# A change to a kernel

A Trainium2 kernel in raw Bass. Each change is traced through the code before it is run; then its result is given, and at the end why.

## The inputs

From the reference program:

~~~python
kernel_name = 'mk_conv_preact_d2_conv_nchw512_r2_31fa46'
~~~

The reference program's inputs, by name, type and shape:

~~~text
x: float32 [8, 256, 32, 32]
L0_conv_w_sta: float32 [128, 256, 1, 1]
L0_conv_b_sta: float32 [128]
L0_conv_w_cv1: float32 [256, 512, 1, 1]
L0_conv_b_cv1: float32 [256]
L0_conv_w_cv2: float32 [256, 512, 1, 1]
L0_conv_b_cv2: float32 [256]
L0_conv_w_cvend: float32 [256, 512, 1, 1]
L0_conv_b_cvend: float32 [256]
L0_conv_w_dwh: float32 [512, 1, 1, 3]
L0_conv_b_dwh: float32 [512]
L0_conv_w_dwv: float32 [512, 1, 3, 1]
L0_conv_b_dwv: float32 [512]
L0_conv_w_ddwh: float32 [512, 1, 1, 3]
L0_conv_b_ddwh: float32 [512]
L0_conv_w_ddwv: float32 [512, 1, 3, 1]
L0_conv_b_ddwv: float32 [512]
L0_conv_w_c1: float32 [512, 512, 1, 1]
L0_conv_b_c1: float32 [512]
L1_conv_w1: float32 [256, 256]
L1_conv_w2: float32 [256, 256]
~~~

## The kernel

This version passes the check below. Parts that the changes do not touch are left out, as marked.

~~~python
# ... lines 1 to 3 stand in the diff
F32 = mybir.dt.float32
F32R = mybir.dt.float32r
# ... lines 6 to 12 stand in the diff
CT = C // P
H = W = 32
N = H * W
HALF = 512
C4 = 512
KT = C4 // P
LEVELS = 3
# ... lines 20 to 31 stand in the diff
        self.sem, self.per, self.credit = sem, per, credit
    def at(self, image, k):
        return image * self.per + k + self.credit
class Steps:
    def __init__(self, eng, counted, image, k=0):
        self.eng, self.counted, self.image, self.k = eng, counted, image, k
    def did(self, ins):
        self.k += 1
        ins.then_inc(self.counted.sem, 1)
    def wait(self):
        self.eng.wait_ge(self.counted.sem, self.counted.at(self.image, self.k))
MIX = 8
def wait(eng, sig, image, k):
    eng.wait_ge(sig.sem, sig.at(image, k))
def image2d(ap):
    return ap.rearrange("p (h w) -> p h w", w=W)
class Chain:
    def __init__(self, ctx, nc):
        def sb(name, shape):
            return ctx.enter_context(nc.sbuf_tensor(name, shape, F32))
# ... lines 52 to 54 left out
        self.wide = sb("wide", [P, LEVELS + 1, N])
        self.pairs = sb("pairs", [P, H, WP])
        self.tall = sb("tall", [P, H + 4, W])
        self.work_a = sb("work_a", [P, (H + 2) * W])
        self.work_b = sb("work_b", [P, N])
        self.loaded = counted("loaded", 16)
        self.zeroed = counted("zeroed", LEVELS)
        self.done = counted("done", MIX * LEVELS)
        self.summed = counted("summed", 6 * LEVELS)
        self.turned = counted("turned", LEVELS)
# ... lines 65 to 67 left out
        self.borders = ctx.enter_context(nc.semaphore("chain_borders"))
        self.gate = ctx.enter_context(nc.semaphore("chain_gate"))
        self.n_borders = 2 + 2
    def borrow(self, ctx):
        def sb(name, shape):
            return ctx.enter_context(self.nc.sbuf_tensor(name, shape, F32))
        self.zero = sb("zero", [P, H, WP])
        self.tall_sum = sb("tall_sum", [P, H + 4, W])
        self.sum_a = sb("sum_a", [P, (H + 2) * W])
        self.sum_b = sb("sum_b", [P, H, W])
# ... lines 78 to 85 left out
    def zero_first(self, act):
        wait(act, self.loaded, 0, 16)
        self.zero_level(0)
    def zero_next(self, act, level):
        wait(act, self.done, 0, MIX * level)
        act.sem_inc(self.gate, 1)
        self.zero_level(level)
    def zero_level(self, level):
        self.nc.scalar.copy(self.zero[:, :, 2:2 + W], self.inner(level)).then_inc(self.zeroed.sem, 1)
    def turned_hi(self, act, i, level, slot, hi):
        wait(act, self.turned, i, level + 1)
        self.nc.scalar.copy(hi, slot).then_inc(self.hi_done.sem, 1)
# ... lines 98 to 116 stand in the diff
        own.did(self.nc.gpsimd.tensor_tensor(out, in0, in1, ALU.add))
    def sum_rows(self):
        return self.sum_a[:, :].rearrange("p (h w) -> p h w", w=W)
    def maxima(self, dve, i, level, *steps):
        src, pairs, tall = self.inner(level), self.pairs, self.tall
        m4, four = image2d(self.work_b[:, :]), image2d(self.work_a[:, 0:N])
        mv = self.work_a[:, :].rearrange("p (h w) -> p h w", w=W)
        for step in steps or range(MIX - 1):
            own = Steps(dve, self.done, i, MIX * level + step)
            if step == 0:
                wait(dve, self.loaded, i, 16)
# ... lines 128 to 140 left out
    def row_maxima(self, dve, i, level):
        self.maxima(dve, i, level, *range(4))
    def column_maxima(self, dve, i, level):
        self.maxima(dve, i, level, *range(4, MIX - 1))
    def larger(self, own, out, in0, in1, first=False):
# ... lines 146 to 148 left out
    def mixture(self, dve, i, level, sums):
        own = Steps(dve, self.done, i, MIX * level + MIX - 1)
# ... lines 151 to 154 left out
    def mixture_of_sums(self, dve, level):
        wait(dve, self.summed, 0, 6 * (level + 1))
        self.mixture(dve, 0, level, self.sum_b[:, :, :])
# ... lines 158 to 160 left out
class Pooled:
    ORDER = (0, 2, 1, 3)
    def __init__(self, ctx, nc, levels, chain):
        self.nc, self.chain = nc, chain
        self.second = ctx.enter_context(nc.sbuf_tensor("pooled", [P, N], F32))
        self.shared = ctx.enter_context(nc.sbuf_tensor("q_all", [P, KT, N], F32R))
# ... lines 167 to 173 stand in the diff
    def load_second(self, sp, i):
        sp.dma_start(self.second[:, :], self.levels[i, :, 2]).then_inc(self.second_in.sem, 16)
    def load_others(self, sp, i):
        sp.dma_start(self.shared[:, 2:4].bitcast(F32), self.levels[i, :, 1:LEVELS + 1:2]).then_inc(self.others_in.sem, 16)
    def hi(self, k):
        return {0: self.other[:, 2], 1: self.shared[:, 0], 2: self.other[:, 0], 3: self.shared[:, 1]}[k]
    def lo(self, k):
        return {0: self.other[:, 3], 1: self.shared[:, 2], 2: self.other[:, 1], 3: self.shared[:, 3]}[k]
    def raw(self, k):
        if k == 0:
            return self.chain.inner(0)
        return image2d(self.second[:, :] if k == 2 else self.lo(k).bitcast(F32))
    def split_hi(self, act, i, n):
        k = self.ORDER[n]
        wait(act, {0: self.chain.loaded, 2: self.second_in}.get(k, self.others_in), i, 16)
        self.nc.scalar.copy(image2d(self.hi(k)), self.raw(k)).then_inc(self.hi_done.sem, 1)
    def split_lo(self, dve, i, n):
        k = self.ORDER[n]
# ... lines 192 to 213 stand in the diff
        spread = sb("spread", [P, B * CT])
        rstd = sb("rstd", [P, B * CT])
        shift = sb("shift", [P, B * CT])
        ps = ctx.enter_context(nc.psum_tensor("ps_a", [P, 2, N], F32))
# ... lines 218 to 224 stand in the diff
        dev_done = sem("a_dev_done")
        var_done = sem("a_var_done")
        eps_done = sem("a_eps_done")
# ... lines 228 to 230 left out
        split_done, low_done = sem("a_split_done"), sem("a_low_done")
        xn_done = sem("a_xn_done")
        sta_done = sem("a_sta_done")
        stem_done = sem("a_stem_done")
        max_done = sem("a_max_done")
        box_ready = sem("a_box_ready")
        stored = pooled.stored
        block = ctx.enter_context(nc.Block())
        x_v = x.rearrange("b (t p) h w -> b p t (h w)", p=P)
        group = B // 2
        def of_group(g):
            return slice(g * group * CT, (g + 1) * group * CT)
        def rows(k):
            return w[k].rearrange("(t p) o -> p t o", p=P)
        @block.sync
        def _(sp):
# ... lines 247 to 266 stand in the diff
                     (keep["columns"][:, :], w["columns"]), (keep["ident"][:, :], consts["ident"])]
            for dst, src in loads:
                act.dma_start(dst, src).then_inc(sta_in, 16)
# ... lines 270 to 293 stand in the diff
                pe.wait_ge(mv_done, (g + 1) * group * CT)
                nc.tensor.matmul(ps_mean[:, of_group(g)], keep["group"][:, :], mv[:, of_group(g), 0],
                                 start=True, stop=True).then_inc(mean_done, 1)
                pe.wait_ge(dev_done, 3 * (g + 1))
                nc.tensor.matmul(ps_var[:, of_group(g)], keep["group"][:, :], spread[:, of_group(g)],
                                 start=True, stop=True).then_inc(var_done, 1)
            def convolve(n, u):
                pe.wait_ge(xn_done, CT * n + CT)
                pe.wait_ge(stem_done, n + 1)
                for h in range(2):
                    for k in range(CT):
                        last = nc.tensor.matmul(ps[:, u, h * HALF:(h + 1) * HALF], w_sta[:, k, :],
# ... lines 306 to 318 left out
        def _(pool):
            nc.gpsimd.memset(keep["minus_half"][:, :], -0.5).then_inc(rstd_done, 1)
            chain.set_sum_borders()
            pool.wait_ge(rstd_done, 1)
            def inverse_deviations(g):
                pool.wait_ge(eps_done, g + 1)
                nc.gpsimd.tensor_tensor(rstd[:, of_group(g)], spread[:, of_group(g)], keep["minus_half"][:, of_group(g)],
                                        ALU.pow).then_inc(rstd_done, 1)
# ... lines 327 to 338 stand in the diff
            def take_stats(i):
                dve.wait_ge(x_in[i], 16)
                for t in range(CT):
                    for h in range(2):
                        nc.vector.bn_stats(stats[:, i, t, h, :], x_all[:, i, t, h * HALF:(h + 1) * HALF]).then_inc(stats_done, 1)
            def deviations(g):
                part = of_group(g)
                dve.wait_ge(stats_done, (g + 1) * group * CT * 2)
# ... lines 347 to 357 left out
                nc.vector.tensor_scalar(spread[:, part], ps_var[:, part], 1e-5, None, ALU.add).then_inc(eps_done, 1)
            def shifts(g):
                part = of_group(g)
                dve.wait_ge(rstd_done, g + 2)
                nc.vector.scalar_tensor_tensor(shift[:, part], ps_mean[:, part], -1.0, rstd[:, part], ALU.mult, ALU.mult).then_inc(shift_done, 1)
                dve.wait_ge(shift_done, g + 1)
            def normalise(n):
                u = n % 2
                dve.wait_ge(sta_done, n + 1)
                for t in range(CT):
                    at = n * CT + t
                    nc.vector.tensor_scalar(xn[:, u, t], x_all[:, n, t], rstd[:, at:at + 1], shift[:, at:at + 1],
# ... lines 370 to 376 stand in the diff
            deviations(0)
            take_stats(group)
            shifts(0)
            normalise(0)
            normalise(1)
            for i in range(group + 1, B):
                take_stats(i)
                if i - group + 1 < group:
                    normalise(i - group + 1)
            deviations(1)
            maximum(0)
# ... lines 388 to 400 stand in the diff
    for part in (hi, lo):
        if part is lo:
            pe.wait_ge(*lo_ready)
        for k in range(N // P):
            first, end = max(rows * k - 2, 0), min(rows * k + rows + 2, H)
            for b in range(first // bank, (end - 1) // bank + 1):
                r0, r1 = max(first, b * bank), min(end, (b + 1) * bank)
                c0 = (r0 - (rows * k - 2)) * W
                last = nc.tensor.matmul(out[:, r0 * W:r1 * W], part[:, k * P:(k + 1) * P],
                                        box[:, c0:c0 + (r1 - r0) * W], start=(b not in started),
# ... lines 411 to 643 stand in the diff
    keep = {k: ctx.enter_context(nc.sbuf_tensor("k_" + k, v, F32)) for k, v in shapes.items()}
    at = 0
    for k, n in COLUMNS.items():
        keep[k] = keep["columns"][:, at:at + n]
        at += n
    keep["taps"] = keep["taps"].rearrange("p (s t k) -> p s t k", s=STAGES, t=KT)
    keep["b_taps"] = keep["b_taps"].rearrange("p (s t) -> p s t", s=STAGES)
    for k, (tiles, cols) in SPLIT.items():
        for part in ("_hi", "_lo"):
            keep[k + part] = ctx.enter_context(nc.sbuf_tensor("k_" + k + part, [P, tiles, cols], F32R))
    return keep
def constants():
    import numpy as np
    ident = np.eye(P, dtype=np.float32)
    group = np.kron(np.eye(P // GROUP), np.full((GROUP, GROUP), 1.0 / GROUP)).astype(np.float32)
# ... lines 659 to 661 left out
def columns(inputs):
    import numpy as np
    def tiles(a):
        return a.reshape(-1, P).T
    cols = [tiles(inputs["L0_conv_b_" + k]) for k in ("sta", "cv1", "cv2", "cvend", "c1")]
# ... lines 667 to 669 left out
    return np.ascontiguousarray(np.concatenate(cols, axis=1))
TILES = N // P
# ... lines 672 to 674 left out
def phase_c(nc, x, out, keep, levels, box, chain, pooled):
    with ExitStack() as ctx:
        def sb(name, shape, dt=F32):
            return ctx.enter_context(nc.sbuf_tensor(name, shape, dt))
# ... lines 679 to 683 left out
        f_all = sb("f_all", [P, KT, N], F32R)
        q_all = pooled.shared
        pooled.other = f_all
# ... lines 687 to 697 left out
        minus_max = sb("c_minus_max", [P, TILES])
# ... lines 699 to 709 left out
        ps_ot = ctx.enter_context(nc.psum_tensor("ps_ot", [P, HALF], F32))
        x_loaded = signal("x_loaded", 16)
        stored = signal("stored", 16)
# ... lines 713 to 718 left out
        c1 = signal("c1", KT)
# ... lines 720 to 722 left out
        cvend = signal("cvend", CT)
# ... lines 724 to 739 left out
        turned = signal("turned", TILES, credit=TILES)
# ... lines 741 to 802 left out
        def _(sp):
            def load_chain(i):
                sp.dma_start(chain.wide[:, 0], levels[i]).then_inc(chain.loaded.sem, 16)
            def step(i, conv, attn, chained):
                if chained:
                    wait(sp, cv, i, 2 * CT)
                    load_chain(i + 1)
                    if attn:
                        wait(sp, turned, i - 1, TILES)
                    pooled.load_second(sp, i + 1)
                if attn:
                    wait(sp, result, i - 1, TILES)
                    sp.dma_start(out_v[i - 1], x1[:, :, :]).then_inc(stored.sem, 16)
                    wait(sp, stored, i - 1, 16)
                if conv:
                    sp.dma_start(x1[:, :, :], x_v[i]).then_inc(x_loaded.sem, 16)
# ... lines 819 to 826 stand in the diff
            def step(i, conv, attn, chained):
                if attn:
                    wait(pool, norm, i - 1, 4)
                    nc.gpsimd.tensor_tensor(rstd[:, :], spread[:, :], keep["minus_half"][:, 0:CT], ALU.pow).then_inc(rstd_done.sem, 1)
            steps(pool, step)
        @block.tensor
        def _(pe):
# ... lines 834 to 839 left out
            def step(i, conv, attn, chained):
# ... lines 841 to 853 left out
                        last = nc.tensor.transpose(slot[:, cols(m)], chain.wide[:, level, cols(m)], keep["ident"][:, :])
# ... lines 855 to 867 left out
                            last = nc.tensor.matmul(slot[:, h * HALF:(h + 1) * HALF], keep["cv1"][:, k, cols(m)], rows,
                                                    start=(k == 0), stop=(k == KT - 1))
# ... lines 870 to 925 left out
                def turn(t):
                    wait(pe, prob_done, i - 1, t + 1)
                    slot = claim("t", t)
                    for m in range(N // P):
                        last = nc.tensor.transpose(slot[:, cols(m)], prob[:, cols(m)], keep["ident"][:, :])
                    last.then_inc(turned.sem, 1)
# ... lines 932 to 943 left out
                        last = nc.tensor.transpose(ps_ot[:, cols(d)], mixed[:, t % 2, cols(d)], keep["ident"][:, :])
                    last.then_inc(back.sem, 1)
                def group_sums(rhs, ps, sig):
                    nc.tensor.matmul(ps[:, 0:CT], keep["group"][:, :], rhs, start=True, stop=True).then_inc(sig.sem, 1)
# ... lines 948 to 1008 left out
                        product_split("c1", m, "c1", tiles_of(a_hi), tiles_of(a_lo), c1, ORDER, when(a_hi_done), when(a_lo_done))
# ... lines 1010 to 1024 left out
        def _(act):
            def step(i, conv, attn, chained):
# ... lines 1027 to 1038 left out
                def exponent(t):
                    wait(act, maxed, i - 1, t + 1)
                    if t:
                        wait(act, turned, i - 1, t)
                    else:
                        wait(act, pooled.lo_done, i - 1, 2)
                    nc.scalar.activation(prob[:, :], slots_of["s", t][:, :], ACT.Exp, bias=minus_max[:, t:t + 1],
                                         accum_out=row_sum[:, t:t + 1]).then_inc(prob_done.sem, 1)
# ... lines 1047 to 1136 left out
                if chained:
                    wait(act, c1, i, KT)
                    pooled.split_hi(act, i + 1, 0)
                    pooled.split_hi(act, i + 1, 1)
                if conv:
                    for m in range(CT):
                        wait(act, cvend, i, m + 1)
                        nc.scalar.activation(a[:, m], slots_of["ce", m][:, :], ACT.Silu, bias=keep["b_cvend"][:, m:m + 1]).then_inc(ended.sem, 1)
                        if chained and m == 0:
# ... lines 1146 to 1155 stand in the diff
            def step(i, conv, attn, chained):
                def outer_taps(n):
# ... lines 1158 to 1174 left out
                def maximum(t):
                    wait(dve, scores, i - 1, t + 1)
                    nc.vector.tensor_reduce(minus_max[:, t:t + 1], slots_of["s", t][:, :], AX, ALU.max, negate=True).then_inc(maxed.sem, 1)
# ... lines 1178 to 1193 left out
                    nc.vector.scalar_tensor_tensor(y[:, m], slots_of["c1", m][:, :], keep["b_c1"][:, m:m + 1], y[:, m],
                                                   ALU.add, ALU.mult).then_inc(gated.sem, 1)
# ... lines 1196 to 1333 left out
                if conv:
                    add_l0(1)
                    wait(dve, bn, i, 4)
                    dve.sem_inc(stats_gate, 1)
# ... lines 1338 to 1342 left out
def program(nc, x, w, consts, levels, out):
    with ExitStack() as ctx:
        keep = kept_tensors(ctx, nc)
        chain = Chain(ctx, nc)
        pooled = Pooled(ctx, nc, levels, chain)
        box = ctx.enter_context(nc.sbuf_tensor("box", [P, 8 * W], F32R))
# ... lines 1349 to 1362 stand in the diff
    for k in ("w1", "w2"):
        arrays["w_" + k] = np.ascontiguousarray(inputs["L1_conv_" + k].T)
    for k, v in constants().items():
        arrays["const_" + k] = v
    aps = {k: nc.dram_tensor("in_" + k, v.shape, F32, kind="ExternalInput").ap() for k, v in arrays.items()}
    levels = nc.dram_tensor("levels", ((LEVELS + 1) * B, P, N), F32, kind="Internal").ap()
# ... lines 1369 to 1371 left out
    consts = {k[6:]: v for k, v in aps.items() if k.startswith("const_")}
# ... lines 1373 to 1375 left out
~~~

## The check

Each version is built for the chip and then run in the instruction-level simulator with its race detector on. The run must end, and the outputs must be finite and agree with the reference within bounds. A version can fail by a data race, a semaphore race, a deadlock, NaN or inf, wrong values, a read of memory that it has not written, or a refusal by the build. The simulator fills memory that was never written with NaN and refuses most reads of bytes that still belong to an earlier tile. The race detector takes semaphore waits and drains, with what follows from them, as order. Queue order serves between TensorE's matmuls and transposes, except in the row-tile case below; on another engine it does not order a compute instruction's write after an earlier compute instruction's read, whatever the distance. It also counts as data races, when nothing orders them, two engines on one PSUM bank and 32-partition quadrant, reads included; two matmuls from different row tiles of one tiling mode into one bank and quadrant; and two Pool instructions in which different Q7 cores both read or both write the same 16 partitions, the cores being counted from each operand's start partition. A wait on an engine's compute instruction covers its earlier compute instructions. Most reads of SBUF or PSUM bytes last written under another tensor's name are refused, padding included.

## Change 1, to the kernel above

~~~diff
--- before.py
+++ after.py
@@ -1,3 +1,4 @@
+import math
 import concourse.bass as bass
 from concourse import mybir
 from contextlib import ExitStack
@@ -6,7 +7,6 @@
 ALU = mybir.AluOpType
 ACT = mybir.ActivationFunctionType
 AX = mybir.AxisListType.X
-RMAX = bass.bass_isa.ReduceOp.max
 P = 128
 B = 8
 C = 256
@@ -20,12 +20,14 @@
 WP = W + 4
 GROUP = C // 32
 T_POOL = 0.9
+EPS = 1e-6
 K2 = 25
 LOWEST = -3.4028235e38
 STAGES = 4
 COLUMNS = {"b_sta": 1, "b_cv1": CT, "b_cv2": CT, "b_cvend": CT, "b_c1": KT,
            "taps": STAGES * KT * 3, "b_taps": STAGES * KT}
 SPLIT = {"w1": (CT, C), "w2": (CT, C), "cvend": (KT, C), "c1": (KT, C4), "cv2": (KT, C)}
+STAGED = {"w1": (0, 1, 0, 512), "w2": (0, 1, 512, 1024), "cvend": (1, 2, 0, 1024), "c1": (2, 4, 0, 1024), "cv2": (4, 5, 0, 1024)}
 EXP_LN, SILU = "natural_log_exp_and_others", "silu_and_others"
 class Signal:
     def __init__(self, sem, per, credit=0):
@@ -98,19 +100,23 @@
     def turned_lo(self, dve, i, level, slot, hi, lo):
         wait(dve, self.hi_done, i, level + 1)
         self.nc.vector.tensor_tensor(lo, slot, hi.bitcast(F32), ALU.subtract).then_inc(self.lo_done.sem, 1)
-    def box_sums_start(self, pool, i, level):
-        wait(pool, self.zeroed, i, 1 + level)
-        own = Steps(pool, self.summed, i, 6 * level)
+    def box_sum_step(self, pool, i, level, step):
+        if step == 0:
+            wait(pool, self.zeroed, i, 1 + level)
+        own = Steps(pool, self.summed, i, 6 * level + step)
         sa = self.sum_a[:, :].rearrange("p (h w) -> p h w", w=WP - 2)
-        self.add(own, sa, self.zero[:, :, 0:WP - 2], self.zero[:, :, 1:WP - 1], first=True)
-        self.add(own, self.sum_b[:, :, :], sa[:, :, 0:W], sa[:, :, 2:W + 2])
-        self.add(own, self.tall_sum[:, 2:H + 2], self.sum_b[:, :, :], self.zero[:, :, 4:WP])
-        self.add(own, self.sum_rows(), self.tall_sum[:, 0:H + 2], self.tall_sum[:, 1:H + 3])
-    def box_sums_end(self, pool, i, level):
-        own = Steps(pool, self.summed, i, 6 * level + 4)
-        sv = self.sum_rows()
-        self.add(own, self.sum_b[:, :, :], sv[:, 0:H], sv[:, 2:H + 2])
-        self.add(own, self.sum_b[:, :, :], self.sum_b[:, :, :], self.tall_sum[:, 4:H + 4])
+        sv, tall, zero = self.sum_rows(), self.tall_sum, self.zero
+        sums = self.sum_b[:, :, :]
+        out, in0, in1 = ((sa, zero[:, :, 0:WP - 2], zero[:, :, 1:WP - 1]),
+                         (sums, sa[:, :, 0:W], sa[:, :, 2:W + 2]),
+                         (tall[:, 2:H + 2], sums, zero[:, :, 4:WP]),
+                         (sv, tall[:, 0:H + 2], tall[:, 1:H + 3]),
+                         (sums, sv[:, 0:H], sv[:, 2:H + 2]),
+                         (sums, sums, tall[:, 4:H + 4]))[step]
+        self.add(own, out, in0, in1, first=step == 0)
+    def box_sums(self, pool, i, level):
+        for step in range(6):
+            self.box_sum_step(pool, i, level, step)
     def add(self, own, out, in0, in1, first=False):
         if not first:
             own.wait()
@@ -167,7 +173,7 @@
         self.other = None
         self.second_in = Signal(ctx.enter_context(nc.semaphore("pooled_second_in")), 16)
         self.others_in = Signal(ctx.enter_context(nc.semaphore("pooled_others_in")), 16)
-        self.stored = [ctx.enter_context(nc.semaphore(f"stored{u}")) for u in range(2)]
+        self.stored = [ctx.enter_context(nc.semaphore(f"stored{n}")) for n in range(B)]
         self.hi_done = Signal(ctx.enter_context(nc.semaphore("pooled_hi")), KT)
         self.lo_done = Signal(ctx.enter_context(nc.semaphore("pooled_lo")), KT)
         self.levels = levels.rearrange("(l b) p n -> b p l n", b=B)
@@ -192,22 +198,20 @@
         wait(dve, self.hi_done, i, n + 1)
         self.nc.vector.tensor_tensor(image2d(self.lo(k)), self.raw(k), image2d(self.hi(k)).bitcast(F32),
                                      ALU.subtract).then_inc(self.lo_done.sem, 1)
-def phase_a(nc, x, w, consts, keep, levels, rmc, box, chain, pooled):
+def phase_a(nc, x, w, consts, keep, levels, x_all, rmc, box, chain, pooled):
     with ExitStack() as ctx:
         def sb(name, shape, dt=F32):
             return ctx.enter_context(nc.sbuf_tensor(name, shape, dt))
         def sem(name):
             return ctx.enter_context(nc.semaphore(name))
-        x_all = sb("x_all", [P, B, CT, N])
         xn = sb("xn", [P, 2, CT, N])
         w_sta = sb("w_sta", [P, CT, P])
         box_raw = sb("box_raw", [P, 8 * W])
-        stem = (pooled.second, chain.work_b)
-        raw, at = {}, 0
-        space = x_all[:, 0:3].rearrange("p b t n -> p (b t n)")
-        for k, (tiles, cols) in SPLIT.items():
-            raw[k] = space[:, at:at + tiles * cols].rearrange("p (t o) -> p t o", t=tiles)
-            at += tiles * cols
+        raw = {}
+        for k, (first, end, lo, hi) in STAGED.items():
+            raw[k] = x_all[:, first:end, 1, lo:hi]
+        def flat(tile, k):
+            return tile[:, :, :].rearrange("p (n t) o -> p n (t o)", n=STAGED[k][1] - STAGED[k][0])
         stats = sb("stats", [P, B, CT, 2, 6])
         mv = sb("mv", [P, B * CT, 2])
         dev = sb("dev", [P, B * CT])
@@ -218,7 +222,8 @@
         ps_mean = ctx.enter_context(nc.psum_tensor("ps_mean", [P, HALF], F32))
         ps_var = ctx.enter_context(nc.psum_tensor("ps_var", [P, HALF], F32))
         x_in = [sem(f"a_x_in{i}") for i in range(B)]
-        sta_in, weights_in, box_in = sem("a_sta_in"), sem("a_weights_in"), sem("a_box_in")
+        sta_in, cv1_in, box_in = sem("a_sta_in"), sem("a_cv1_in"), sem("a_box_in")
+        weights_in = {k: sem(f"a_{k}_in") for k in SPLIT}
         stats_done = sem("a_stats_done")
         mv_done = sem("a_mv_done")
         mean_done = sem("a_mean_done")
@@ -247,20 +252,18 @@
             for i in range(B):
                 sp.dma_start(x_all[:, i], x_v[i]).then_inc(x_in[i], 16)
             sp.dma_start(box_raw[:, :], consts["box"]).then_inc(box_in, 16)
-            sp.dma_start(keep["cv1"][:, :, :], rows("cv1")).then_inc(weights_in, 16)
-            sp.wait_ge(xn_done, 3 * CT)
+            sp.dma_start(keep["cv1"][:, :, :], rows("cv1")).then_inc(cv1_in, 16)
             for k in SPLIT:
-                sp.dma_start(raw[k], rows(k)).then_inc(weights_in, 16)
-            def store(n, u):
+                sp.wait_ge(xn_done, STAGED[k][1] * CT)
+                n = STAGED[k][1] - STAGED[k][0]
+                for j in range(n):
+                    sp.dma_start(raw[k][:, j].rearrange("p (t o) -> p t o", o=SPLIT[k][1]),
+                                 w[k].rearrange("(n t p) o -> n p t o", p=P, n=n)[j]).then_inc(weights_in[k], 16)
+            for n in range(B):
                 sp.wait_ge(stem_done, n + 3)
-                sp.dma_start(levels[n], stem[u][:, :]).then_inc(stored[u], 16)
-            store(0, 0)
-            store(1, 1)
-            sp.wait_ge(stored[0], 16)
-            sp.dma_start(chain.wide[:, 0], levels[0]).then_inc(chain.loaded.sem, 16)
-            with sp.Fori(1, B // 2) as pair:
-                for u in range(2):
-                    store(pair * 2 + u, u)
+                if n == 0:
+                    sp.dma_start(chain.wide[:, 0], x_all[:, 0, 0]).then_inc(chain.loaded.sem, 16)
+                sp.dma_start(levels[n], x_all[:, n, 0]).then_inc(stored[n], 16)
         @block.scalar
         def _(act):
             loads = [(keep["group"][:, :], consts["group"]), (w_sta[:, :, :], rows("sta")),
@@ -270,24 +273,30 @@
             nc.scalar.preload_act_table_set(SILU)
             act.wait_ge(sta_in, 16 * len(loads))
             act.sem_inc(stem_done, 2)
-            def silu(n, u):
+            def silu(n):
                 act.wait_ge(sta_done, n + 3)
-                if u is not n:
-                    act.wait_ge(max_done, n - 1)
-                nc.scalar.activation(stem[u][:, :], ps[:, u], ACT.Silu, bias=keep["b_sta"]).then_inc(stem_done, 1)
-            silu(0, 0)
-            silu(1, 1)
-            act.wait_ge(weights_in, 16 * (1 + len(SPLIT)))
+                nc.scalar.activation(x_all[:, n, 0], ps[:, n % 2], ACT.Silu, bias=keep["b_sta"]).then_inc(stem_done, 1)
+            def split(k):
+                act.wait_ge(weights_in[k], 16 * (STAGED[k][1] - STAGED[k][0]))
+                nc.scalar.copy(flat(keep[k + "_hi"], k), raw[k]).then_inc(split_done, 1)
+            for n in range(3):
+                silu(n)
+            act.wait_ge(chain.borders, chain.n_borders)
+            chain.zero_first(act)
+            silu(3)
+            act.wait_ge(cv1_in, 16)
             for k in range(1, KT):
                 nc.scalar.mul(keep["cv1"][:, k], keep["cv1"][:, k], T_POOL ** k).then_inc(scaled_done, 1)
-            for k in SPLIT:
-                nc.scalar.copy(keep[k + "_hi"][:, :, :], raw[k]).then_inc(split_done, 1)
-            act.wait_ge(chain.borders, chain.n_borders)
-            chain.zero_first(act)
-            with act.Fori(1, B // 2) as pair:
-                for u in range(2):
-                    act.wait_ge(stored[u], pair * 16)
-                    silu(pair * 2 + u, u)
+            split("w1")
+            split("w2")
+            silu(4)
+            split("cvend")
+            silu(5)
+            split("c1")
+            silu(6)
+            split("cv2")
+            chain.zero_next(act, 1)
+            silu(7)
         @block.tensor
         def _(pe):
             def statistics(g):
@@ -327,12 +336,12 @@
             def low_parts(names):
                 for k in names:
                     pool.wait_ge(split_done, list(SPLIT).index(k) + 1)
-                    nc.gpsimd.tensor_tensor(keep[k + "_lo"][:, :, :], raw[k], keep[k + "_hi"][:, :, :].bitcast(F32),
+                    nc.gpsimd.tensor_tensor(flat(keep[k + "_lo"], k), raw[k], flat(keep[k + "_hi"], k).bitcast(F32),
                                             ALU.subtract).then_inc(low_done, 1)
             inverse_deviations(0)
+            inverse_deviations(1)
+            chain.box_sums(pool, 0, 0)
             low_parts(("w1", "w2"))
-            inverse_deviations(1)
-            chain.box_sums_start(pool, 0, 0)
             low_parts(("cvend", "c1", "cv2"))
         @block.vector
         def _(dve):
@@ -370,7 +379,7 @@
                                             ALU.mult, ALU.add).then_inc(xn_done, 1)
             def maximum(n):
                 dve.wait_ge(stem_done, n + 3)
-                nc.vector.reduce_max(rmc[:, n:n + 1], stem[n % 2][:, :], AX).then_inc(max_done, 1)
+                nc.vector.reduce_max(rmc[:, n:n + 1], x_all[:, n, 0], AX).then_inc(max_done, 1)
             chain.set_max_borders()
             for i in range(group):
                 take_stats(i)
@@ -388,13 +397,18 @@
             shifts(1)
             normalise(group)
             maximum(1)
+            first_maxima = ((0, 1, 2), (3, 4), (5, 6))
             for n in range(group + 1, B):
                 maximum(n - 3)
                 normalise(n)
+                chain.maxima(dve, 0, 0, *first_maxima[n - group - 1])
             dve.wait_ge(box_in, 16)
             nc.vector.tensor_copy(box[:, :], box_raw[:, :]).then_inc(box_ready, 1)
-            for n in range(B - 3, B):
-                maximum(n)
+            maximum(B - 3)
+            chain.mixture_of_sums(dve, 0)
+            maximum(B - 2)
+            chain.maxima(dve, 0, 1, 0, 1, 2)
+            maximum(B - 1)
 def box_sum(nc, pe, box, out, hi, lo, lo_ready):
     rows, bank = P // W, HALF // W
     started = set()
@@ -411,233 +425,208 @@
                                         stop=(part is lo and k == N // P - 1), skip_group_check=True)
                 started.add(b)
     return last
-def phase_b(nc, keep, levels, rmc, box, chain, pooled):
+def phase_b(nc, keep, levels, x_all, rmc, box, chain, pooled):
     with ExitStack() as ctx:
         def sb(name, shape, dt=F32):
             return ctx.enter_context(nc.sbuf_tensor(name, shape, dt))
         def sem(name):
             return ctx.enter_context(nc.semaphore("b_" + name))
-        y_in = sb("y_in", [P, 2, N])
-        e = sb("e", [P, 2, N])
-        ey = sb("ey", [P, 2, N])
+        total = LEVELS * B
+        y = [x_all[:, n, 0] for n in range(B)]
+        e, ey, r = ([x_all[:, k + u, 1] for u in range(2)] for k in (0, 2, 4))
+        newton = x_all[:, 6, 1]
         e_hi = sb("e_hi", [P, 2, N], F32R)
         e_lo = sb("e_lo", [P, 2, N], F32R)
         ey_hi = sb("ey_hi", [P, 2, N], F32R)
         ey_lo = sb("ey_lo", [P, 2, N], F32R)
-        r = sb("r", [P, 2, N])
-        newton = sb("newton", [P, 2, N])
-        y_out = sb("y_out", [P, 2, N])
-        tile_max = sb("tile_max", [P, 1])
-        batch_max = sb("batch_max", [P, 1])
+        tile_max = sb("tile_max", [P, LEVELS])
+        batch_max = sb("batch_max", [P, LEVELS])
         minus_max = sb("minus_max", [P, 1])
-        eps = sb("eps", [P, 1])
-        ps_t = ctx.enter_context(nc.psum_tensor("ps_t", [P, 2, N], F32))
-        ps_e = ctx.enter_context(nc.psum_tensor("ps_e", [P, N], F32))
+        eps_shift = sb("eps_shift", [P, 1])
+        eps = sb("eps", [P, LEVELS])
+        ps_t = ctx.enter_context(nc.psum_tensor("ps_t", [P, N], F32))
+        ps_e = ctx.enter_context(nc.psum_tensor("ps_e", [P, 2, N], F32))
         ps_ey = ctx.enter_context(nc.psum_tensor("ps_ey", [P, N], F32))
-        loaded = [sem(f"loaded{u}") for u in range(2)]
         turned = sem("turned")
         exp_done, e_hi_done, e_lo_done = sem("exp_done"), sem("e_hi_done"), sem("e_lo_done")
         ey_done, ey_hi_done, ey_lo_done = sem("ey_done"), sem("ey_hi_done"), sem("ey_lo_done")
         sum_e_done, sum_ey_done = sem("sum_e_done"), sem("sum_ey_done")
-        r_done, newton_done, y_done = sem("r_done"), sem("newton_done"), sem("y_done")
-        col_max_done, tile_max_done = sem("col_max_done"), sem("tile_max_done")
-        batch_max_done, minus_max_done = sem("batch_max_done"), sem("minus_max_done")
-        eps_set, gate = sem("eps_set"), sem("gate")
+        log_done, r_done = sem("log_done"), sem("r_done")
+        residual_done, newton_done, y_done = sem("residual_done"), sem("newton_done"), sem("y_done")
+        tile_max_done, spread_done, batch_max_done = sem("tile_max_done"), sem("spread_done"), sem("batch_max_done")
+        shifts_done, eps_set = sem("shifts_done"), sem("eps_set")
         stored = pooled.stored
         block = ctx.enter_context(nc.Block())
-        def images(eng, head, step, tail, unroll_final=False):
-            def level_of(level, final):
-                def one(h, u, m=None):
-                    step(level, level * (B // 2) + h, h, u, m, behind=m != 0, ahead=2 if m is None else min(2, B - 1 - m), final=final)
-                head(level, final)
-                if final and unroll_final:
-                    for m in range(B):
-                        one(m // 2, m % 2, m)
-                else:
-                    one(0, 0, 0)
-                    with eng.Fori(0, B // 2 - 2) as h:
-                        one(h, 1)
-                        one(h + 1, 0)
-                    for m in range(B - 3, B):
-                        one(m // 2, m % 2, m)
-                tail(level, level * (B // 2) + B // 2, final)
-            with eng.Fori(0, LEVELS - 1) as level:
-                level_of(level, False)
-            level_of(LEVELS - 1, True)
+        def level_starts(s):
+            return s >= 0 and s % B == 0
         @block.sync
         def _(sp):
-            def load(q, u):
-                n = q * 2 + u
-                sp.wait_ge(turned, n + 1)
-                sp.wait_ge(stored[u], q * 16 + 16)
-                sp.dma_start(y_in[:, u], levels[n]).then_inc(loaded[u], 16)
-            def store(q, u):
-                n = q * 2 + u
-                sp.wait_ge(y_done, n + 3)
-                sp.dma_start(levels[n + B], y_out[:, u]).then_inc(stored[u], 16)
-            def head(level, final):
-                for u in range(2):
-                    load(level * (B // 2) + 1, u)
-                if final:
+            for m in range(total):
+                sp.wait_ge(y_done, m + 1)
+                sp.dma_start(levels[m + B], y[m % B]).then_inc(stored[m % B], 16)
+                if m == B + 1:
+                    sp.wait_ge(stored[0], 16 * 3)
                     pooled.load_second(sp, 0)
-            def step(level, q, h, u, m, behind, ahead, final):
-                if m is None or m < (B - 4 if final else B - 2):
-                    load(q + 2, u)
-                if final and m == 3:
-                    sp.wait_ge(stored[0], 16 * ((B // 2) * LEVELS + 1))
+                if m == 2 * B + 1:
+                    sp.wait_ge(stored[0], 16 * 4)
                     pooled.load_others(sp, 0)
-                if behind:
-                    store(q - 1 + u, 1 - u)
-            for u in range(2):
-                load(0, u)
-            images(sp, head, step, lambda level, q, final: store(q - 1, 1), unroll_final=True)
         @block.tensor
         def _(pe):
-            def turn(q, u):
-                n = q * 2 + u
-                pe.wait_ge(loaded[u], q * 16 + 16)
-                pe.wait_ge(ey_done, n + 1)
+            def turn(m):
+                if m >= B:
+                    pe.wait_ge(y_done, m - B + 1)
+                if m:
+                    pe.wait_ge(ey_done, m)
                 for k in range(N // P):
-                    last = nc.tensor.transpose(ps_t[:, u, k * P:(k + 1) * P], y_in[:, u, k * P:(k + 1) * P], keep["ident"][:, :])
+                    cols = slice(k * P, (k + 1) * P)
+                    last = nc.tensor.transpose(ps_t[:, cols], y[m % B][:, cols], keep["ident"][:, :])
                 last.then_inc(turned, 1)
-            def sum_e(q, u):
-                n = q * 2 + u
-                pe.wait_ge(e_hi_done, n + 1)
-                pe.wait_ge(newton_done, n * 2 + 1)
-                box_sum(nc, pe, box, ps_e, e_hi[:, u], e_lo[:, u], (e_lo_done, n + 1)).then_inc(sum_e_done, 1)
-            def sum_ey(q, u):
-                n = q * 2 + u
-                pe.wait_ge(ey_hi_done, n + 1)
-                pe.wait_ge(y_done, n + 2)
-                box_sum(nc, pe, box, ps_ey, ey_hi[:, u], ey_lo[:, u], (ey_lo_done, n + 3)).then_inc(sum_ey_done, 1)
-            def head(level, final):
-                for u in range(2):
-                    turn(level * (B // 2), u)
-            def step(level, q, h, u, m, behind, ahead, final):
-                sum_e(q, u)
-                if ahead == 2:
-                    turn(q + 1, u)
-                if behind:
-                    sum_ey(q - 1 + u, 1 - u)
-            pe.sem_inc(turned, 2)
-            pe.sem_inc(sum_ey_done, 2)
-            images(pe, head, step, lambda level, q, final: sum_ey(q - 1, 1))
+            def sum_e(m):
+                pe.wait_ge(e_hi_done, m + 1)
+                if m > 1:
+                    pe.wait_ge(newton_done, m - 1)
+                box_sum(nc, pe, box, ps_e[:, m % 2], e_hi[:, m % 2], e_lo[:, m % 2], (e_lo_done, m + 1)).then_inc(sum_e_done, 1)
+            def sum_ey(m):
+                pe.wait_ge(ey_hi_done, m + 1)
+                if m:
+                    pe.wait_ge(y_done, m)
+                box_sum(nc, pe, box, ps_ey, ey_hi[:, m % 2], ey_lo[:, m % 2], (ey_lo_done, m + 1)).then_inc(sum_ey_done, 1)
+            def spread_max(level):
+                pe.wait_ge(tile_max_done, level + 1)
+                nc.tensor.matmul(ps_e[:, 1, 0:P], tile_max[:, level:level + 1].to_broadcast([P, P]), keep["ident"][:, :],
+                                 start=True, stop=True).then_inc(spread_done, 1)
+            spread_max(0)
+            for s in range(-2, total):
+                if s and level_starts(s):
+                    spread_max(s // B)
+                if s >= 0:
+                    sum_ey(s)
+                if s + 2 < total:
+                    turn(s + 2)
+                if 0 <= s + 1 < total:
+                    if level_starts(s) or s == -1:
+                        pe.wait_ge(batch_max_done, max(s, 0) // B + 1)
+                    sum_e(s + 1)
         @block.scalar
         def _(act):
-            def exponent(q, u):
-                n = q * 2 + u
-                act.wait_ge(turned, n + 3)
-                nc.scalar.activation(e[:, u], ps_t[:, u], ACT.Exp, bias=minus_max[:, 0:1]).then_inc(exp_done, 1)
-                act.wait_ge(exp_done, n + 1)
-                nc.scalar.copy(e_hi[:, u], e[:, u]).then_inc(e_hi_done, 1)
-            def product_hi(q, u):
-                n = q * 2 + u
-                act.wait_ge(ey_done, n + 3)
-                act.wait_ge(sum_ey_done, n + 1)
-                nc.scalar.copy(ey_hi[:, u], ey[:, u]).then_inc(ey_hi_done, 1)
-            def estimate(q, u):
-                n = q * 2 + u
-                act.wait_ge(sum_e_done, n + 1)
-                nc.scalar.activation(r[:, u], ps_e[:, :], ACT.Ln, bias=eps[:, 0:1]).then_inc(r_done, 1)
-                act.wait_ge(r_done, n * 2 + 1)
-                nc.scalar.activation(r[:, u], r[:, u], ACT.Exp, scale=-1.0).then_inc(r_done, 1)
-            def head(level, final):
+            def exponent(m):
+                u = m % 2
+                act.wait_ge(turned, m + 1)
+                if m > 1:
+                    act.wait_ge(e_lo_done, m - 1)
+                    act.wait_ge(sum_e_done, m - 1)
+                nc.scalar.activation(e[u], ps_t[:, :], ACT.Exp, bias=minus_max[:, 0:1]).then_inc(exp_done, 1)
+                act.wait_ge(exp_done, m + 1)
+                nc.scalar.copy(e_hi[:, u], e[u]).then_inc(e_hi_done, 1)
+            def product_hi(m):
+                act.wait_ge(ey_done, m + 1)
+                if m > 1:
+                    act.wait_ge(sum_ey_done, m - 1)
+                nc.scalar.copy(ey_hi[:, m % 2], ey[m % 2]).then_inc(ey_hi_done, 1)
+            def estimate(m):
+                u = m % 2
+                act.wait_ge(sum_e_done, m + 1)
+                if m > 1:
+                    act.wait_ge(newton_done, m - 1)
+                nc.scalar.activation(r[u], ps_e[:, u], ACT.Ln, bias=eps[:, m // B:m // B + 1]).then_inc(log_done, 1)
+                act.wait_ge(log_done, m + 1)
+                nc.scalar.activation(r[u], r[u], ACT.Exp, scale=-1.0).then_inc(r_done, 1)
+            def set_eps(level):
                 act.wait_ge(batch_max_done, level + 1)
-                nc.scalar.mul(minus_max[:, :], batch_max[:, :], -1.0).then_inc(minus_max_done, 1)
-                act.wait_ge(minus_max_done, level + 1)
-                exponent(level * (B // 2), 0)
-                exponent(level * (B // 2), 1)
-                product_hi(level * (B // 2), 0)
-            def step(level, q, h, u, m, behind, ahead, final):
-                estimate(q, u)
-                if ahead == 2:
-                    exponent(q + 1, u)
-                if ahead:
-                    product_hi(q + u, 1 - u)
-                if m == B - 2 and not final:
-                    chain.zero_next(act, level + 1)
+                nc.scalar.activation(eps[:, level:level + 1], batch_max[:, level:level + 1], ACT.Exp,
+                                     bias=eps_shift[:, 0:1]).then_inc(eps_set, 1)
+                act.wait_ge(eps_set, level + 1)
             nc.scalar.preload_act_table_set(EXP_LN)
-            act.wait_ge(eps_set, 1)
-            images(act, head, step, lambda level, q, final: None)
+            act.wait_ge(shifts_done, 2)
+            for s in range(-2, total):
+                first = level_starts(s)
+                if s >= 0 and not first:
+                    estimate(s)
+                if 0 <= s + 1 < total:
+                    product_hi(s + 1)
+                if s + 2 < total:
+                    exponent(s + 2)
+                if first:
+                    set_eps(s // B)
+                    estimate(s)
+                if s == 8:
+                    chain.zero_next(act, 2)
         @block.gpsimd
         def _(pool):
-            def e_low(q, u):
-                pool.wait_ge(e_hi_done, q * 2 + u + 1)
-                nc.gpsimd.tensor_tensor(e_lo[:, u], e[:, u], e_hi[:, u].bitcast(F32), ALU.subtract).then_inc(e_lo_done, 1)
-            def product_low(q, u):
-                pool.wait_ge(ey_hi_done, q * 2 + u + 1)
-                nc.gpsimd.tensor_tensor(ey_lo[:, u], ey[:, u], ey_hi[:, u].bitcast(F32), ALU.subtract).then_inc(ey_lo_done, 1)
-            def head(level, final):
-                pool.wait_ge(tile_max_done, level + 1)
-                pool.sem_inc(gate, 1)
-                nc.gpsimd.partition_all_reduce(batch_max[:, :], tile_max[:, :], P, RMAX).then_inc(batch_max_done, 1)
-                e_low(level * (B // 2), 0)
-                e_low(level * (B // 2), 1)
-                product_low(level * (B // 2), 0)
-            def step(level, q, h, u, m, behind, ahead, final):
-                if ahead == 2:
-                    e_low(q + 1, u)
-                if ahead:
-                    product_low(q + u, 1 - u)
-                if m == 0:
-                    chain.box_sums_end(pool, 0, level)
-                if m == B - 2 and not final:
-                    chain.box_sums_start(pool, 0, level + 1)
-            pool.sem_inc(ey_lo_done, 2)
-            nc.gpsimd.memset(eps[:, :], 1e-6).then_inc(eps_set, 1)
-            images(pool, head, step, lambda level, q, final: None)
+            def e_low(m):
+                u = m % 2
+                pool.wait_ge(e_hi_done, m + 1)
+                nc.gpsimd.tensor_tensor(e_lo[:, u], e[u], e_hi[:, u].bitcast(F32), ALU.subtract).then_inc(e_lo_done, 1)
+            def product_low(m):
+                u = m % 2
+                pool.wait_ge(ey_hi_done, m + 1)
+                nc.gpsimd.tensor_tensor(ey_lo[:, u], ey[u], ey_hi[:, u].bitcast(F32), ALU.subtract).then_inc(ey_lo_done, 1)
+            for s in range(-2, total):
+                if 0 <= s + 1 < total:
+                    product_low(s + 1)
+                if s + 2 < total:
+                    e_low(s + 2)
+                for level, begin in ((1, 0), (2, 9)):
+                    if begin <= s < begin + 6:
+                        chain.box_sum_step(pool, 0, level, s - begin)
         @block.vector
         def _(dve):
-            def product(q, u):
-                n = q * 2 + u
-                dve.wait_ge(exp_done, n + 1)
-                dve.wait_ge(ey_lo_done, n + 1)
-                nc.vector.tensor_tensor(ey[:, u], ps_t[:, u], e[:, u], ALU.mult).then_inc(ey_done, 1)
-            def residual(q, u):
-                n = q * 2 + u
-                dve.wait_ge(r_done, n * 2 + 2)
-                dve.wait_ge(y_done, n + 1)
-                nc.vector.scalar_tensor_tensor(newton[:, u], ps_e[:, :], 1e-6, r[:, u], ALU.add, ALU.mult).then_inc(newton_done, 1)
-            def improve(q, u):
-                n = q * 2 + u
-                dve.wait_ge(newton_done, n * 2 + 3)
-                nc.vector.scalar_tensor_tensor(newton[:, u], newton[:, u], 2.0, r[:, u], ALU.subtract, ALU.mult).then_inc(newton_done, 1)
-            def divide(q, u):
-                n = q * 2 + u
-                dve.wait_ge(newton_done, n * 2 + 4)
-                dve.wait_ge(sum_ey_done, n + 3)
-                dve.wait_ge(stored[u], q * 16 + 16 * (B // 2))
-                nc.vector.scalar_tensor_tensor(y_out[:, u], newton[:, u], -1.0, ps_ey[:, :], ALU.mult, ALU.mult).then_inc(y_done, 1)
-            def maximum(q, h, u):
-                dve.wait_ge(y_done, q * 2 + u + 3)
-                nc.vector.reduce_max(rmc[:, bass.ds(h * 2 + u, 1)], y_out[:, u], AX).then_inc(col_max_done, 1)
-            def head(level, final):
-                dve.wait_ge(col_max_done, level * B + 1)
-                nc.vector.reduce_max(tile_max[:, :], rmc[:, :], AX).then_inc(tile_max_done, 1)
-                product(level * (B // 2), 0)
-                chain.row_maxima(dve, 0, level)
-            def step(level, q, h, u, m, behind, ahead, final):
-                residual(q, u)
-                if ahead:
-                    product(q + u, 1 - u)
-                if behind:
-                    divide(q - 1 + u, 1 - u)
-                improve(q, u)
-                if m == 0:
-                    chain.column_maxima(dve, 0, level)
-                if behind and not final:
-                    maximum(q - 1 + u, h - 1 + u, 1 - u)
-                if m == B - 3:
-                    chain.mixture_of_sums(dve, level)
-            def tail(level, q, final):
-                divide(q - 1, 1)
-                if not final:
-                    maximum(q - 1, B // 2 - 1, 1)
-            dve.sem_inc(ey_done, 2)
-            dve.sem_inc(newton_done, 2)
-            dve.sem_inc(y_done, 2)
-            dve.sem_inc(col_max_done, 1)
-            images(dve, head, step, tail)
+            def product(m):
+                u = m % 2
+                dve.wait_ge(exp_done, m + 1)
+                if m > 1:
+                    dve.wait_ge(ey_lo_done, m - 1)
+                nc.vector.tensor_tensor(ey[u], ps_t[:, :], e[u], ALU.mult).then_inc(ey_done, 1)
+            def residual(m):
+                u = m % 2
+                dve.wait_ge(r_done, m + 1)
+                nc.vector.scalar_tensor_tensor(ps_e[:, u], ps_e[:, u], eps[:, m // B:m // B + 1], r[u], ALU.add, ALU.mult).then_inc(residual_done, 1)
+            def improve(m):
+                u = m % 2
+                dve.wait_ge(residual_done, m + 1)
+                if m:
+                    dve.wait_ge(y_done, m)
+                nc.vector.scalar_tensor_tensor(newton, ps_e[:, u], 2.0, r[u], ALU.subtract, ALU.mult).then_inc(newton_done, 1)
+            def divide(m):
+                n = m % B
+                dve.wait_ge(newton_done, m + 1)
+                dve.wait_ge(sum_ey_done, m + 1)
+                dve.wait_ge(stored[n], 16 * (m // B + 1))
+                if m < total - B:
+                    nc.vector.tensor_tensor_reduce(y[n], newton, ps_ey[:, :], -1.0, LOWEST, ALU.mult, ALU.max,
+                                                   rmc[:, n:n + 1]).then_inc(y_done, 1)
+                else:
+                    nc.vector.scalar_tensor_tensor(y[n], newton, -1.0, ps_ey[:, :], ALU.mult, ALU.mult).then_inc(y_done, 1)
+            def reduce_tile(level):
+                nc.vector.reduce_max(tile_max[:, level:level + 1], rmc[:, :], AX).then_inc(tile_max_done, 1)
+            def reduce_batch(level):
+                dve.wait_ge(spread_done, level + 1)
+                nc.vector.reduce_max(batch_max[:, level:level + 1], ps_e[:, 1, 0:P], AX).then_inc(batch_max_done, 1)
+            reduce_tile(0)
+            reduce_batch(0)
+            dve.wait_ge(batch_max_done, 1)
+            nc.vector.tensor_scalar(minus_max[:, :], batch_max[:, 0:1], -1.0, None, ALU.mult).then_inc(shifts_done, 1)
+            nc.vector.tensor_scalar(eps_shift[:, :], batch_max[:, 0:1], -1.0, math.log(EPS), ALU.mult, ALU.add).then_inc(shifts_done, 1)
+            for s in range(-1, total):
+                if s and level_starts(s):
+                    dve.wait_ge(y_done, s)
+                    reduce_tile(s // B)
+                if s + 1 < total:
+                    product(s + 1)
+                if s and level_starts(s):
+                    reduce_batch(s // B)
+                if s >= 0:
+                    residual(s)
+                    improve(s)
+                    divide(s)
+                if 0 <= s < 4:
+                    chain.maxima(dve, 0, 1, s + 3)
+                if s == 7:
+                    chain.mixture_of_sums(dve, 1)
+                if 9 <= s < 9 + MIX - 1:
+                    chain.maxima(dve, 0, 2, s - 9)
+                if s == 17:
+                    chain.mixture_of_sums(dve, 2)
 def kept_tensors(ctx, nc):
     shapes = {"ident": [P, P], "group": [P, P], "cv1": [P, KT, C],
               "columns": [P, sum(COLUMNS.values())], "minus_half": [P, B * CT]}
@@ -819,8 +808,8 @@
                 if chained:
                     wait(sp, c1, i, KT)
                     pooled.load_others(sp, i + 1)
-            for u in range(2):
-                sp.wait_ge(pooled.stored[u], 16 * (B // 2) * (LEVELS + 1))
+            for n in range(B):
+                sp.wait_ge(pooled.stored[n], 16 * (LEVELS + 1))
             steps(sp, step)
         @block.gpsimd
         def _(pool):
@@ -1146,10 +1135,10 @@
                             level_hi(2)
                             pooled.split_hi(act, i + 1, 2)
                             pooled.split_hi(act, i + 1, 3)
+            for n in range(B):
+                act.wait_ge(pooled.stored[n], 16 * (LEVELS + 1))
             for n in range(KT):
                 pooled.split_hi(act, 0, n)
-            for u in range(2):
-                act.wait_ge(pooled.stored[u], 16 * (B // 2) * (LEVELS + 1))
             steps(act, step)
         @block.vector
         def _(dve):
@@ -1349,14 +1338,16 @@
         with ExitStack() as stem_and_levels:
             chain.borrow(stem_and_levels)
             rmc = stem_and_levels.enter_context(nc.sbuf_tensor("rmc", [P, B], F32))
-            phase_a(nc, x, w, consts, keep, levels, rmc, box, chain, pooled)
-            phase_b(nc, keep, levels, rmc, box, chain, pooled)
+            x_all = stem_and_levels.enter_context(nc.sbuf_tensor("x_all", [P, B, CT, N], F32))
+            phase_a(nc, x, w, consts, keep, levels, x_all, rmc, box, chain, pooled)
+            phase_b(nc, keep, levels, x_all, rmc, box, chain, pooled)
         phase_c(nc, x, out, keep, levels, box, chain, pooled)
 def kernel(**inputs):
     import numpy as np
     import concourse.bacc as bacc
     from concourse.bass_utils import run_bass_kernel_spmd
-    nc = bacc.Bacc("TRN2", target_bir_lowering=False, num_devices=1)
+    nc = bacc.Bacc("TRN2", target_bir_lowering=False, num_devices=1,
+                   dynamic_dma_scratch_size=8192)
     arrays = {"x": np.ascontiguousarray(inputs["x"]), "columns": columns(inputs)}
     for k in ("sta", "cv1", "cv2", "cvend", "c1"):
         arrays["w_" + k] = np.ascontiguousarray(inputs["L0_conv_w_" + k][:, :, 0, 0].T)
~~~

### Trace

1. The diff, in order.
- `EPS` and `STAGED` are added, `RMAX` goes.
- The box sums become single steps counted on `summed`.
- `stored` becomes 8 semaphores.
- Phase A: stems go to `x_all[:, n, 0]`, raw weights to `x_all[:, .., 1]`. `weights_in` is one per weight, loops are unrolled, and level 0 of the chain plus three steps of level 1 move in.
- Phase B: `y`, `e`, `ey`, `r`, `newton` live in `x_all`. `ps_t` has 2 banks, `ps_e` 4, `ps_ey` 2. The batch maximum goes through a matmul, and `minus_max` is fixed at level 0 with `eps` per level.
- Phase C: waits on `stored[n]`. Program: `x_all` is allocated outside, the DMA scratch is 8192.

2. Space in bytes per partition, phase B.
- Kept: 512+512+4096+300+64+40960 = 46444.
- Chain: 16384+4608+4608+4352+4096 = 34048. Pooled: 20480. Box: 1024.
- Borrowed: 4608+4608+4352+4096 = 17664. `rmc` 32, `x_all` 65536.
- Phase B's own: four of 8192 plus 44 = 32812.
- Total 218040. The Trainium skill (SBUF) gives 224 KiB active less the DMA scratch: 229376-8192 = 221184. It fits by about 3,000, small padding not counted. With 16384 it would not have fitted, so the scratch line is needed. PSUM: 2+4+2 = 8 banks, exactly full.

3. Staged weights. `w1` is 2x256 = 512 columns of image 0; `w2` is columns 512 to 1024. `c1` is 4x512 = 2048 = two images of 1024, loaded by n=2 DMAs, and `split` waits for 32. `flat` gives `[P,2,1024]` on both sides. Does a load overwrite live x? `sp.wait_ge(xn_done, STAGED[k][1] * CT)` is 2, 2, 4, 8, 10: the last image concerned is normalised, and its earlier `bn_stats` precede on the same engine. Closed.

4. Stem writes. `silu(n)` waits `sta_done` n+3. That is the convolution of image n, after `xn_done` 2n+2, so plane 0 of image n is no longer read. PSUM slot `n % 2` is guarded by `stem_done, n + 1`.

5. Can phase A lock up? ACT stops after `silu(2)` in `zero_first` for `chain.loaded`, which SP issues only after `xn_done` 10. `normalise(4)` needs `sta_done` 5, convolution 2, `stem_done` 3: `silu(0)`. It also needs `shifts(1)`, `rstd_done` 3, and Pool now runs `inverse_deviations(1)` before the box sums. None of these needs anything from ACT beyond its stop. DVE's `maximum(4)` needs `silu(4)`, behind `split("w2")`, whose load was issued earlier. `zero_next(act, 1)` needs `done` 8, the mixture after `maximum(5)`; `silu(5)` is already issued and Pool's six sums need only `zeroed` 1. No cycle.

6. Chain data in phase A. Level 1 maxima step 0 reads what `mixture_of_sums(dve, 0)` wrote, with only `maximum(6)` between. The removed head had a `col_max_done` wait covering this. `Steps(dve, self.done, i, MIX * level + step)` makes any `own.wait()` there a wait for 8, which is the mixture; whether step 0 calls it stands in left-out lines 128 to 140. No fault is printed, but some risk stays. For level 2 the `spread_done` wait at s=8 lies between.

7. Phase B first trips. DVE: `reduce_tile(0)`, PE spreads, out[m,n] = tile_max[n] in `ps_e[:, 1]`; `reduce_batch(0)`, then `shifts_done` 2. PE: turn 0; turn 1 after `ey_done` 1; `sum_e(0)` after `batch_max_done` 1. ACT: exponent 0; product_hi 0, exponent 1; product_hi 1, exponent 2 (`turned` 3, `sum_e_done` 1), `set_eps(0)`, estimate 0. PE at s=0 runs sum_ey 0, turn 2, sum_e 1. Each need is met by an earlier item.

8. Buffer reuse.
- `e[u]`: `e_lo_done` m-1 covers the hi copy and Pool; `turned` m+1 implies `ey_done` m, hence DVE's product.
- `e_hi`: `sum_e_done` m-1.
- `ey`: `ey_lo_done` m-1. `ey_hi`: `sum_ey_done` m-1; Pool's read is covered through `ey_done`.
- `e_lo`, `ey_lo`: the hi signals imply the PE sums.
- `r[u]`: `newton_done` m-1. `newton`: `y_done` m.
- `ps_e[u]`: `newton_done` m-1 before `sum_e(m)`. `ps_t`: `ey_done` m before turn m. `ps_ey`: `y_done` m.
No bank pair is left unordered. Each DVE instruction has one PSUM tensor input, and writes to PSUM are fp32.

9. Level boundary s=8. DVE waits `y_done` 8, `reduce_tile(1)`, `product(9)`, then `spread_done` 2. PE: spread 1 (its slot was last read by improve 7, before `y_done` 8), sum_ey 8, turn 10, `batch_max_done` 2, sum_e 9. ACT: product_hi 9, exponent 10, `set_eps(1)`, estimate 8. No cycle. `rmc` is rewritten by divide 8 only after `spread_done`, which implies the earlier reduction. At s=16 it is the same with 3; for m from 16 the maximum is dropped, as no level follows.

10. Values. Every level uses exp(y - max0), and eps is exp(max_l - max0 + log 1e-6): numerator and denominator carry the same factor, so the quotient is unchanged. (t-2)*r times -1 times the sum is the former Newton step. The fused maximum takes scale -1.0 and starts from `LOWEST`; that the scale precedes the maximum is how its arguments read.

11. Chain in phase B. Pool: level 1 at s=0..5, level 2 at s=9..14; DVE mixtures at s=7 and s=17. Maxima 3 to 6 at s=0..3, then 0 to 6 at s=9..15: seven plus one per level. `zeroed` 3 comes at ACT's s=8, after `done` 16. Closed.

12. Stores. `stored[0]` is 16, 32, 48, 64 after phase A and m=0, 8, 16. `load_second` at m=9 waits 48 for `levels[16]`; `load_others` waits 64. Divide's wait 16*(m//B+1) guards `y[n]`, so two stores on one semaphore never overlap. In phase C the last stores may still read `x_all` when its bytes are reused: SP and ACT wait for 64 on all eight first, Pool and the split lows follow from them. DVE's other opening lines are left out.

13. Weighing. No printed line fails. The riskiest new access is `f_all` over `x_all` while stores run, closed by `act.wait_ge(pooled.stored[n], 16 * (LEVELS + 1))` ahead of `split_hi`. What remains rests on left-out waits in `maxima`. The forecast is a pass.

Verdict before the run: it passes the check (chance of passing: 73 in 100).

### Result

The version passed the check. It also gave the right result on a Trainium2 chip.

## Why change 1 passed

A near version failed with a data race:

~~~text
RaceCondition: Single-core race (core 0)
WRITE(f_all) without proper synchronization with prior op READ(x_all) that updates stored4 to 64, but this WRITE only waited on stored4 >= 48. The prior op is SDMA packets on HWDGE queue of SP (qSPDynamicHW) engines 0,1,2,3,4,5,6,7,8,9,10,11,12,13,14,15 (#47 on engine 0).
Prior Instruction I-450 :  SP DMACopy wait:S[b_y_done]>=21 out=[dt.float32@levels_set+3670016:[[1024, 128], [1, 1024]]] in=[dt.float32@x_all_set+8192:[[16384, 128], [1, 1024]]] queue=qSPDynamicHW mode=Copy oob_is_err=True cce_op=AluOpType.bypass single_packet=False ant_dge_precooked=True  update:S[stored4]+=16
[cut]
~~~

From that version to this one:

~~~diff
--- before.py
+++ after.py
@@ -1136,8 +1136,8 @@
                             pooled.split_hi(act, i + 1, 2)
                             pooled.split_hi(act, i + 1, 3)
+            for n in range(B):
+                act.wait_ge(pooled.stored[n], 16 * (LEVELS + 1))
             for n in range(KT):
                 pooled.split_hi(act, 0, n)
-            for n in range(B):
-                act.wait_ge(pooled.stored[n], 16 * (LEVELS + 1))
             steps(act, step)
         @block.vector
~~~

The place most easily broken is the handover from `x_all` to phase C. Phase B's last stores, `sp.dma_start(levels[m + B], y[m % B]).then_inc(stored[m % B], 16)`, read `x_all` while `phase_c` puts `f_all` (`pooled.other`) on bytes freed with it. ACT's `split_hi` writes `hi(0)` and `hi(2)`, both in `f_all`. Each `stored[n]` reaches 16 in phase A and 16 more per level: 64. The passing version runs `act.wait_ge(pooled.stored[n], 16 * (LEVELS + 1))` for all eight before the `split_hi` loop, so every store has finished reading.

The near version had the same waits after that loop. Its message names a WRITE(f_all) against the READ(x_all) of I-450, the store that takes `stored4` to 64; the write had only waited on `stored4 >= 48`. I-450 waits `b_y_done` 21, so it is m=20, image 4 of the last level. The 48 fits `dve.wait_ge(stored[n], 16 * (m // B + 1))` in `divide(20)`, likely inherited through later semaphores. The writing instruction is cut from the message; a `split_hi` copy is likely, as the moved lines are the only difference.

The rule, from the check and the message: a compute write over bytes that a DMA of SP reads needs a wait from which that DMA's completion follows, here one on its full count. The skill's DMA page likewise lets only the full increment count.

The trace in hindsight. The forecast was right. Step 12 decided it, with the wait for 64 on all eight semaphores ahead of `split_hi`, and step 13 named that line. Recounted: 218040 bytes against 221184 leaves about 3,000; `stored[0]` runs 16, 32, 48, 64; PSUM takes 2+4+2 banks. Step 6 rested on left-out lines of `maxima`, step 12 on DVE's left-out opening lines in phase C, and step 10 partly on a reading of the fused maximum's arguments; step 2 took padding as small. The pass settles these for the simulator, and the correct chip result supports the values.

To carry over. When a tensor that DMAs still store from is released and another takes its bytes, check that each engine's first write to the new tensor comes after a wait on the last store's full semaphore count, not an earlier round's.
